# A change to a kernel

A Trainium2 kernel in raw Bass. Each change is traced through the code before it is run; then its result is given, and at the end why.

## The inputs

From the reference program:

~~~python
kernel_name = 'mk_adaln_ffn_d2_seqx_r8_da0e74'
~~~

The reference program's inputs, by name, type and shape:

~~~text
x: float32 [128, 32, 128]
fside_BxS_0: float32 [128, 32]
cond_1024: float32 [128, 128]
L0_ffn_gate_weight: float32 [8, 128]
L0_ffn_gate_bias: float32 [8]
L0_ffn_up_weights: float32 [8, 64, 128]
L0_ffn_down_weights: float32 [8, 128, 64]
L0_ffn_shared_up_weight: float32 [256, 128]
L0_ffn_shared_down_weight: float32 [128, 256]
L1_cond_Wz: float32 [256, 128]
L1_cond_bz: float32 [128]
L1_cond_Wr: float32 [256, 128]
L1_cond_br: float32 [128]
L1_cond_Wh: float32 [256, 128]
L1_cond_bh: float32 [128]
L1_cond_Wp: float32 [128, 128]
L1_cond_bp: float32 [128]
L1_ffn_ln1_w: float32 [128]
L1_ffn_ln1_b: float32 [128]
L1_ffn_w_qkv: float32 [128, 384]
L1_ffn_w_proj: float32 [128, 128]
L1_ffn_ln2_w: float32 [128]
L1_ffn_ln2_b: float32 [128]
L1_ffn_gate_w: float32 [128, 8]
L1_ffn_gate_b: float32 [8]
L1_ffn_w1: float32 [8, 128, 512]
L1_ffn_w2: float32 [8, 512, 128]
~~~

## The kernel

This version passes the check below. Parts that the changes do not touch are left out, as marked.

~~~python
import concourse.bass as bass
from concourse import mybir
from contextlib import ExitStack
F32 = mybir.dt.float32
BF16 = mybir.dt.bfloat16
I32 = mybir.dt.int32
ALU = mybir.AluOpType
ACT = mybir.ActivationFunctionType
AX = mybir.AxisListType
P = 128
B, N, D = 128, 32, 128
T = B * N
G = T // P
BG = P // N
MU, TOL, EPS, ITERS = 0.1, 1e-9, 1e-12, 31
HALF = G // 2
HB = HALF * BG
class Memory:
    def __init__(self, nc, ctx):
        self.nc, self.ctx = nc, ctx
    def sb(self, name, shape, dt=F32):
        return self.ctx.enter_context(self.nc.sbuf_tensor(name, shape, dt))
    def ps(self, name, shape, dt=F32):
        return self.ctx.enter_context(self.nc.psum_tensor(name, shape, dt))
    def sem(self, name):
        return self.ctx.enter_context(self.nc.semaphore(name))
class Chain:
    def __init__(self, eng, sem, start=0):
        self.eng, self.sem, self.n = eng, sem, start
    def step(self, ins):
        ins.then_inc(self.sem, 1)
        self.n = self.n + 1
        self.eng.wait_ge(self.sem, self.n)
def high_halves(t):
    return t[:].bitcast(BF16).rearrange("p k (m two) -> p k m two", two=2)[:, :, :, 1]
# ... lines 36 to 65 left out
def sinkhorn(nc, io, consts, K, KT, u_last, v_last, early, x_n, zeros, sorted_x, cleared):
    ident, ident_b, same_batch, own_batch, ones, neg_tol, rounds = consts
    with ExitStack() as ctx:
# ... lines 69 to 85 left out
        still = mem.sb("still", [1, 2, ITERS])
# ... lines 87 to 121 left out
            def _(pool):
                nc.gpsimd.memset(zeros[:], 0.0).then_inc(s["zeroed"], 1)
                nc.gpsimd.iota(early.prefer[:], pattern=[[-1, 8]], base=8, channel_multiplier=0,
                               allow_small_or_imprecise_dtypes=True).then_inc(early.pref, 1)
            @block.scalar
            def _(act):
                act.wait_ge(s["xt_in"], 16)
                nc.scalar.activation(KT[:], KT[:], ACT.Exp, scale=-1.0 / MU).then_inc(s["kt_exp"], 1)
                act.wait_ge(s["x_in"], 16)
                nc.scalar.activation(K[:], K[:], ACT.Exp, scale=-1.0 / MU).then_inc(s["k_exp"], 1)
                act.wait_ge(s["k_scaled"], 1)
                nc.scalar.copy(ktp[:, 0, :], KT[:]).then_inc(s["part1"], 1)
                act.wait_ge(s["k_scaled"], 2)
                nc.scalar.copy(kp[:, 0, :], K[:]).then_inc(s["part1"], 1)
            @block.tensor
            def _(pe):
                pe.wait_ge(s["ksum_ready"], 1)
                nc.tensor.matmul(ps_v[0][:, 0:B], ones[:], ktsum[:], start=True, stop=True).then_inc(s["sums_mm"], 1)
                pe.wait_ge(s["ksum_ready"], 2)
                nc.tensor.matmul(ps_v[1][:, 0:G], same_batch[:], ksum[:], start=True, stop=True).then_inc(s["sums_mm"], 1)
            @block.vector
            def _(dve):
                v = nc.vector
                c = Chain(dve, s["dve"])
                dve.wait_ge(s["kt_exp"], 1)
                v.tensor_reduce(ktsum[:], KTv, AX.X, ALU.add).then_inc(s["ksum_ready"], 1)
                dve.wait_ge(s["k_exp"], 1)
                v.tensor_reduce(ksum[:], Kv, AX.X, ALU.add).then_inc(s["ksum_ready"], 1)
                dve.wait_ge(s["sums_mm"], 1)
                c.step(v.tensor_scalar(ktinv[:], ps_v[0][:, 0:B], EPS, None, ALU.max))
                c.step(v.reciprocal(ktinv[:], ktinv[:]))
                dve.wait_ge(s["cr_in"], 32)
                c.step(v.tensor_tensor(ktinv[:], ktinv[:], c_t[:], ALU.mult))
                v.tensor_tensor(KTv, KTv, ktinv[:, :, None].broadcast_to([P, B, N]), ALU.mult).then_inc(s["k_scaled"], 1)
                dve.wait_ge(s["sums_mm"], 2)
                c.step(v.tensor_scalar(kinv[:], ps_v[1][:, 0:G], EPS, None, ALU.max))
                c.step(v.reciprocal(kinv[:], kinv[:]))
                v.tensor_tensor(Kv, Kv, kinv[:, :, None].broadcast_to([P, G, D]), ALU.mult).then_inc(s["k_scaled"], 1)
                for n, (whole, parts) in enumerate(((KT, ktp), (K, kp))):
                    dve.wait_ge(s["k_scaled"], n + 1)
                    dve.wait_ge(s["part1"], n + 1)
                    c.step(v.tensor_tensor(rest[:], whole[:], parts[:, 0, :], ALU.subtract))
                    c.step(v.tensor_copy(parts[:, 1, :], rest[:]))
                    c.step(v.tensor_tensor(parts[:, 2, :], rest[:], parts[:, 1, :], ALU.subtract))
                dve.wait_ge(s["cr_in"], 32)
                c.step(v.tensor_tensor(r_blk[:], r_t[:, :, None].broadcast_to([P, G, BG]),
                                       own_batch[:, None, :].broadcast_to([P, G, BG]), ALU.mult))
                c.step(v.tensor_copy(u3[:, 0, :], r_blk[:].rearrange("p g b -> p (g b)")))
                c.step(v.tensor_tensor(u3[:, 1, :], u3[:, 0, :], high_halves(u3)[:, 0, :], ALU.subtract))
                c.step(v.tensor_tensor(u3[:, 2, :], u3[:, 1, :], high_halves(u3)[:, 1, :], ALU.subtract))
                c.step(v.tensor_copy(u_hist[:, 0, :].rearrange("p (g b) -> p g b", b=BG),
                                     own_batch[:, None, :].broadcast_to([P, G, BG])))
                c.step(v.tensor_copy(u_hist[:, 1, :], u3[:, 0, :]))
                c.step(v.memset(v_hist[:, 0, :], 0.0))
        ends = {}
        with nc.Block() as block:
            @block.tensor
            def _(pe):
                uh, vh = high_halves(u3), high_halves(v3)
                def products(out, parts, moving, h, done):
                    for g in range(HALF):
                        gg = h * HALF + g
                        for part in range(3):
                            last = nc.tensor.matmul(out[:, 12 * g:12 * g + 12], parts[:, part, gg * P:(gg + 1) * P],
                                                    moving[:, :, gg * BG:(gg + 1) * BG],
                                                    start=part == 0, stop=part == 2)
                    last.then_inc(done, 1)
                with nc.tensor.Fori(0, ITERS) as i:
                    for h in range(2):
                        pe.wait_ge(s["u_ready"], i * 2 + h + 1)
                        products(ps_v[h], kp, uh, h, s["v_mm"])
                    for h in range(2):
                        pe.wait_ge(s["v_ready"], i * 2 + h + 1)
                        products(ps_u[h], ktp, vh, h, s["u_mm"])
            @block.vector
            def _(dve):
                v = nc.vector
                uh, vh = high_halves(u3), high_halves(v3)
                dve.sem_inc(s["u_ready"], 2)
                def scaled(ps, h, num, out3, highs, chain, done):
                    cols = slice(h * HB, (h + 1) * HB)
                    chain.step(v.tensor_reduce(tot[:, h, :], ps[:, 0:12 * HALF].rearrange("p (g k b) -> p g b k", k=3, b=BG),
                                               AX.X, ALU.add))
                    chain.step(v.tensor_scalar(den[:, h, :], tot[:, h, :], EPS, None, ALU.max))
                    if num is None:
                        chain.step(v.reciprocal(out3[:, 0, cols], den[:, h, :]))
                    else:
                        chain.step(v.reciprocal(inv[:, h, :], den[:, h, :]))
                        chain.step(v.tensor_tensor(out3[:, 0, cols], inv[:, h, :], num[:, cols], ALU.mult))
                    v.tensor_tensor(out3[:, 1, cols], out3[:, 0, cols], highs[:, 0, cols], ALU.subtract).then_inc(done, 1)
                base = 18
                r_flat = r_blk[:].rearrange("p g b -> p (g b)")
                with nc.vector.Fori(0, ITERS) as i:
                    c = Chain(dve, s["dve"], i * 14 + base)
                    for h in range(2):
                        dve.wait_ge(s["v_mm"], i * 2 + h + 1)
                        dve.wait_ge(s["v_kept"], i * 2 + h + 1)
                        scaled(ps_v[h], h, None, v3, vh, c, s["v_two"])
                    for h in range(2):
                        dve.wait_ge(s["u_mm"], i * 2 + h + 1)
                        dve.wait_ge(s["u_kept"], i * 2 + h + 1)
                        scaled(ps_u[h], h, r_flat, u3, uh, c, s["u_two"])
            @block.gpsimd
            def _(pool):
                g = nc.gpsimd
                vh, uh = high_halves(v3), high_halves(u3)
                pool.sem_inc(s["u_read"], 1)
                with nc.gpsimd.Fori(0, ITERS) as i:
                    for two, t3, high, ready in (("v_two", v3, vh, "v_ready"), ("u_two", u3, uh, "u_ready")):
                        for h in range(2):
                            cols = slice(h * HB, (h + 1) * HB)
                            pool.wait_ge(s[two], i * 2 + h + 1)
                            g.tensor_tensor(t3[:, 2, cols], t3[:, 1, cols], high[:, 1, cols],
                                            ALU.subtract).then_inc(s[ready], 1)
                        if t3 is v3:
                            pool.wait_ge(s["u_kept"], i * 2 + 2)
                            pool.wait_ge(s["u_read"], i + 1)
                            g.tensor_tensor(u_diff[:], u_hist[:, i + 1, :], u_hist[:, i, :],
                                            ALU.subtract).then_inc(s["diffed"], 1)
            @block.scalar
            def _(act):
                act.sem_inc(s["v_kept"], 2)
                act.sem_inc(s["u_kept"], 2)
                with nc.scalar.Fori(0, ITERS) as i:
                    for h in range(2):
                        cols = slice(h * HB, (h + 1) * HB)
                        act.wait_ge(s["v_two"], i * 2 + h + 1)
                        nc.scalar.copy(v_hist[:, i + 1, cols], v3[:, 0, cols]).then_inc(s["v_kept"], 1)
                    act.wait_ge(s["diffed"], i + 1)
                    nc.scalar.activation(over[:, 0, :], u_diff[:], ACT.Abs).then_inc(s["u_read"], 1)
                    act.wait_ge(s["u_read"], i + 2)
                    nc.scalar.activation(over[:, 1, :], over[:, 0, :], ACT.Relu, bias=neg_tol[:],
                                         accum_out=moved[:, bass.ds(i, 1)]).then_inc(s["judged"], 1)
                    act.wait_ge(s["judged"], i + 1)
                    for h in range(2):
                        cols = slice(h * HB, (h + 1) * HB)
                        act.wait_ge(s["u_two"], i * 2 + h + 1)
                        nc.scalar.copy(u_hist[:, i + 2, cols], u3[:, 0, cols]).then_inc(s["u_kept"], 1)
        with nc.Block() as block:
            @block.tensor
            def _(pe):
                nc.tensor.matmul(ps_v[0][0:1, 0:ITERS], ones[:, 0:1], moved[:], start=True, stop=True).then_inc(s["overs"], 1)
            @block.vector
            def _(dve):
                v = nc.vector
                c = Chain(dve, s["kdone"])
                dve.wait_ge(s["overs"], 1)
                c.step(v.tensor_scalar(still[:, 0, :], ps_v[0][0:1, 0:ITERS], 0.0, float(2 * ITERS), ALU.is_gt, ALU.mult))
                c.step(v.tensor_tensor(still[:, 1, :], still[:, 0, :], rounds[:], ALU.add))
                c.step(v.tensor_reduce(stop[:], still[:, 1, :], AX.X, ALU.min))
                c.step(v.tensor_scalar(stop_i[:], stop[:], float(ITERS), None, ALU.min))
                k = v.value_load(stop_i[0:1, 0:1], min_val=0, max_val=ITERS)
                c.step(v.tensor_reduce(u_last[:], u_hist[:, k + 1, :].rearrange("p (g b) -> p g b", b=BG), AX.X, ALU.add))
                c.step(v.tensor_tensor(v_last[:], v_hist[:, k, :], c_t[:], ALU.mult))
class EarlyWeights:
    def __init__(self, mem):
        self.wx = mem.sb("gru_wx", [P, 3, D])
        self.wh = mem.sb("gru_wh", [P, 3, D])
        self.wp = mem.sb("gru_wp", [P, D])
        self.bias = mem.sb("gru_b", [P, 4])
        self.h_in = mem.sb("h_in", [P, B])
        self.up = mem.sb("up0", [P, 6 * P])
        self.down = mem.sb("down0", [P, 6, D])
        self.gate_w = mem.sb("gate_w0", [P, 8])
        self.gate_b = mem.sb("gate_b0", [P, 8])
        self.prefer = mem.sb("prefer0", [P, 8])
        self.gru_in = mem.sem("gru_in")
        self.ffn_in = mem.sem("ffn_in")
        self.gate_in = mem.sem("gate_in")
        self.pref = mem.sem("pref")
class Schedule:
    J, JR, STEPS = 6, 4, 4
    ORDER = (4, 5, 0, 1, 2, 3)
    QS = N // STEPS
    PAIRS = QS * J
    UPS_FIRST = 12
    DOWNS_FIRST = 8
    ACT_CAP = 3
    RELUS = 3
    def __init__(self):
        ups = [("up", p) for p in range(self.UPS_FIRST, self.PAIRS)]
        downs = [("down", p) for p in range(self.DOWNS_FIRST, self.PAIRS)]
        left = []
        for k in range(max(len(ups), len(downs))):
            left += ups[k:k + 1] + downs[k:k + 1]
        self.slots = [left[3 * t:3 * t + 3] for t in range(N)]
        self.shared = [self.ORDER[p % self.J] >= self.JR for p in range(self.PAIRS)]
        self.act_at = [[] for _ in range(N)]
        self.gate_at = [[] for _ in range(N + 1)]
        self.add_at = [[] for _ in range(N)]
        waiting, carried = [], []
        for t in range(N):
            fresh = carried
            carried = []
            for k, (what, p) in enumerate(self.slots[t]):
                if what == "up":
                    (fresh if k == 0 else carried).append(p)
                elif p % self.J == self.J - 1:
                    self.add_at[t].append(p // self.J)
            waiting += [("relu", p) for p in fresh] + [("square", p) for p in fresh if not self.shared[p]]
            self.act_at[t], waiting = waiting[:self.ACT_CAP], waiting[self.ACT_CAP:]
            self.gate_at[t if t >= N - 2 * self.STEPS else t + 1] += [p for what, p in self.act_at[t] if what == ("relu" if self.shared[p] else "square")]
        assert not waiting and not carried
        lead = list(range(self.UPS_FIRST))
        late = [p for p in lead if not self.shared[p]]
        self.relus = self.count([lead] + [[p for what, p in ops if what == "relu"] for ops in self.act_at])
        self.squares = self.count([lead] + [[p for what, p in ops if what == "square"] for ops in self.act_at])
        self.late = late[self.JR:self.JR + 2]
        self.late_at = [late[self.JR + 2 + k:self.JR + 3 + k] for k in range(N)]
        self.gates = self.count([late[:self.JR + 2]] + [x + y for x, y in zip(self.late_at, self.gate_at)])
    def count(self, groups):
        order = [p for group in groups for p in group]
        return {p: k + 1 for k, p in enumerate(order)}
def plan_ffn_gru(nc, io, consts, K, KT, u_last, v_last, pt_n, x_n, x1, ys, early, w1, w2, w_ready):
    ident = consts[0]
    E, GE = 8, 4
    CH = 4
    W = 512
    CB = CH * BG
    Z, R, C = range(3)
    S = Schedule()
    J, JR, STEPS, QS, PAIRS, ORDER = S.J, S.JR, S.STEPS, S.QS, S.PAIRS, S.ORDER
    SLOTS_H = S.UPS_FIRST + 2
    wx, wh, wp, bias, h_in, up, down = early.wx, early.wh, early.wp, early.bias, early.h_in, early.up, early.down
    gate_w, gate_b, prefer = early.gate_w, early.gate_b, early.prefer
    cw_d = nc.dram_tensor("cw_d", (E, T), F32, kind="Internal").ap()
    with ExitStack() as ctx:
        mem = Memory(nc, ctx)
        scores = mem.sb("scores", [P, G, E])
        biased = mem.sb("biased", [P, G, E])
        pair_hi = mem.sb("pair_hi", [P, 2 * G, 2])
        pair_lo = mem.sb("pair_lo", [P, 2 * G, 2])
        best = mem.sb("best", [P, 2 * G])
        second = mem.sb("second", [P, 2 * G])
        third = mem.sb("third", [P, 2 * G])
        gmask = mem.sb("gmask", [P, G, 2])
        eq = mem.sb("eq", [P, G, E])
        top = mem.sb("top", [P, G])
        hot = mem.sb("hot", [P, 2, G, E])
        cw = mem.sb("cw", [P, G, E])
        relu = mem.sb("relu", [P, S.RELUS, W])
        act2 = mem.sb("act2", [P, SLOTS_H, W])
        cw_b = mem.sb("cw_b", [P, 2, JR, W])
        gate = mem.sb("gate", [P, 3, B])
        rh = mem.sb("rh", [P, B])
        zh = mem.sb("zh", [P, B])
        kept = mem.sb("kept", [P, B])
        fresh = mem.sb("fresh", [P, B])
        ps_h = [mem.ps(f"ps_h{k}", [P, W]) for k in range(2)]
        ps_y = [mem.ps(f"ps_y{k}", [P, W]) for k in range(2)]
        ps_r = mem.ps("ps_gr", [P, 512])
        ps_z = mem.ps("ps_gz", [P, 512])
        ps_c = [mem.ps(f"ps_gc{k}", [P, 512]) for k in range(2)]
        ps_p = ps_c[1]
        ps_t = ps_c
        ps_l = ps_r[:, 0:G * E].rearrange("p (g e) -> p g e", e=E)
        ps_w = (ps_z, ps_c[0], ps_c[1])
        cw_t = K[0:E, :]
        cw_nb = cw_t.rearrange("e (n b) -> e n b", b=B)
        pt_nb = pt_n[:].rearrange("p (n b) -> p n b", b=B)
        scaled, t_mm, pt_ready, turned, l_mm, scored, dve_s, weighed, w_mm, w_even, w_odd, w_out, w_back0, w_back1 = (
            mem.sem("p_" + n) for n in ("scaled", "t_mm", "pt_ready", "turned", "l_mm", "scored", "dve", "weighed", "w_mm",
                                        "w_even", "w_odd", "w_out", "w_back0", "w_back1"))
        w_back = (w_back0, w_back1)
        h_mm, y_mm, relu_done, squared, gated, y_read = (
            mem.sem("f_" + n) for n in ("h_mm", "y_mm", "relu_done", "squared", "gated", "y_read"))
        gates_mm, c_mm, p_mm, r_done, z_done, c_done, h_done, rh_done, y_done, own = (
            mem.sem("g_" + n) for n in ("gates_mm", "c_mm", "p_mm", "r_done", "z_done", "c_done", "h_done", "rh_done",
                                        "y_done", "own"))
        with nc.Block() as block:
            @block.sync
            def _(sp):
                sp.wait_ge(w_even, G // CH // 2)
                sp.wait_ge(w_odd, G // CH // 2)
                sp.dma_start(cw_d[:, 0:2 * W], cw_t[:, 0:2 * W]).then_inc(w_out, 16)
                sp.dma_start(cw_d[:, 2 * W:T], cw_t[:, 2 * W:T]).then_inc(w_out, 16)
                for q in range(QS):
                    tok = slice(q * W, (q + 1) * W)
                    sp.wait_ge(w_out, 32)
                    if q >= 2:
                        sp.wait_ge(gated, S.gates[(q - 1) * J - 1])
                    for half in range(2):
                        sp.dma_start(cw_b[half * 64:half * 64 + 64, q % 2],
                                     cw_d[:, tok].rearrange("(j h) w -> h j w", h=2)[half][None].broadcast_to([64, JR, W])
                                     ).then_inc(w_back[q % 2], 16)
                    if q == 1:
                        sp.dma_start(w1[:], io["w1"]).then_inc(w_ready, 16)
                        sp.dma_start(w2[:], io["w2"]).then_inc(w_ready, 16)
            @block.tensor
            def _(pe):
                mm = nc.tensor.matmul
                def turn_plan(c):
                    pe.wait_ge(scaled, c + 1)
                    if c >= 2:
                        pe.wait_ge(pt_ready, c - 1)
                    for gg in range(c * CH, (c + 1) * CH):
                        last = nc.tensor.transpose(ps_t[c % 2][:, (gg - c * CH) * P:(gg - c * CH + 1) * P],
                                                   K[:, gg * P:(gg + 1) * P], ident[:])
                    last.then_inc(t_mm, 1)
                def logits(c):
                    pe.wait_ge(pt_ready, c + 1)
                    for gg in range(c * CH, (c + 1) * CH):
                        last = mm(ps_l[:, gg, :], KT[:, gg * P:(gg + 1) * P], gate_w[:], start=True, stop=True)
                    last.then_inc(l_mm, 1)
                def turn_weights(c):
                    if c >= 3:
                        pe.wait_ge(w_odd if c % 2 == 0 else w_even, (c - 3) // 2 + 1)
                    for g in range(CH):
                        last = nc.tensor.transpose(ps_w[c % 3][0:E, g * P:(g + 1) * P], cw[:, c * CH + g, :], ident[:])
                    last.then_inc(w_mm, 1)
                def hidden(p):
                    q, k = divmod(p, J)
                    j = ORDER[k]
                    if p >= 2:
                        pe.wait_ge(relu_done, S.relus[p - 2])
                    mm(ps_h[p % 2][:], up[:, j * P:(j + 1) * P], pt_n[:, q * W:(q + 1) * W], start=True, stop=True).then_inc(h_mm, 1)
                def output(p):
                    q, k = divmod(p, J)
                    if k == 0 and q >= 2:
                        pe.wait_ge(y_read, q - 1)
                    if p < S.UPS_FIRST and S.shared[p]:
                        pe.wait_ge(squared, S.squares[p])
                    else:
                        pe.wait_ge(gated, S.gates[p])
                    mm(ps_y[q % 2][:], down[:, ORDER[k], :], act2[:, p % SLOTS_H, :], start=k == 0, stop=k == J - 1).then_inc(y_mm, 1)
                def ffn(slots):
                    for what, p in slots:
                        if what == "up":
                            hidden(p)
                        else:
                            output(p)
                def from_x(t):
                    if t % STEPS == 0:
                        pe.wait_ge(y_read, t // STEPS + 1)
                    if t >= 1:
                        pe.wait_ge(z_done, t)
                    mm(ps_r[:, 0:B], wx[:, R, :], x1[:, t, :], start=True, stop=False)
                    mm(ps_z[:, 0:B], wx[:, Z, :], x1[:, t, :], start=True, stop=False)
                    mm(ps_c[t % 2][:, 0:B], wx[:, C, :], x1[:, t, :], start=True, stop=False)
                pe.wait_ge(early.gate_in, 32)
                for c in range(G // CH):
                    turn_plan(c)
                    if c >= 1:
                        logits(c - 1)
                logits(G // CH - 1)
                pe.wait_ge(early.ffn_in, 48)
                pe.wait_ge(turned, G // CH)
                for p in range(S.UPS_FIRST):
                    hidden(p)
                for p in (0, 1):
                    output(p)
                pe.wait_ge(weighed, 1)
                pe.wait_ge(scored, 1)
                for c in range(G // CH):
                    turn_weights(c)
                for p in range(2, S.DOWNS_FIRST):
                    output(p)
                pe.wait_ge(early.gru_in, 80)
                from_x(0)
                for t in range(N):
                    q, k = divmod(t, STEPS)
                    slots = S.slots[t]
                    if k == 0:
                        if q >= 1:
                            pe.wait_ge(h_done, q)
                        h = h_in[:]
                    else:
                        pe.wait_ge(y_done, t)
                        h = ys[:, t - 1, :]
                    mm(ps_r[:, 0:B], wh[:, R, :], h, start=False, stop=True).then_inc(gates_mm, 1)
                    mm(ps_z[:, 0:B], wh[:, Z, :], h, start=False, stop=True).then_inc(gates_mm, 1)
                    ffn(slots[:1])
                    pe.wait_ge(rh_done, t + 1)
                    mm(ps_c[t % 2][:, 0:B], wh[:, C, :], rh[:], start=False, stop=True).then_inc(c_mm, 1)
                    if t + 1 < N:
                        from_x(t + 1)
                    ffn(slots[1:2])
                    if k == STEPS - 1 and q < QS - 1:
                        pe.wait_ge(y_done, t + 1)
                        mm(ps_p[:, 0:B], wp[:], ys[:, t, :], start=True, stop=True).then_inc(p_mm, 1)
                    ffn(slots[2:])
            @block.scalar
            def _(act):
                fn = nc.scalar.activation
                def rectify(p):
                    act.wait_ge(h_mm, p + 1)
                    if p >= S.RELUS:
                        before = p - S.RELUS
                        if before in S.squares:
                            act.wait_ge(squared, S.squares[before])
                        else:
                            act.wait_ge(gated, S.gates[before])
                    fn(relu[:, p % S.RELUS, :], ps_h[p % 2][:], ACT.Relu).then_inc(relu_done, 1)
                def square(p):
                    act.wait_ge(relu_done, S.relus[p])
                    if p >= SLOTS_H:
                        act.wait_ge(y_mm, p - SLOTS_H + 1)
                    fn(act2[:, p % SLOTS_H, :], relu[:, p % S.RELUS, :], ACT.Square).then_inc(squared, 1)
                def ffn(ops):
                    for what, p in ops:
                        if what == "relu":
                            rectify(p)
                        else:
                            square(p)
                for c in range(G // CH):
                    act.wait_ge(pt_ready, c + 1)
                    nc.scalar.copy(pt_nb[:, :, c * CB:(c + 1) * CB].rearrange("p n b -> p b n"),
                                   KT[:, c * CH * P:(c + 1) * CH * P].rearrange("p (b n) -> p b n", n=N)).then_inc(turned, 1)
                act.wait_ge(l_mm, G // CH)
                fn(scores[:], ps_l, ACT.Sigmoid).then_inc(scored, 1)
                for p in range(S.UPS_FIRST):
                    rectify(p)
                    square(p)
                for c in range(0, G // CH, 2):
                    act.wait_ge(w_mm, c + 1)
                    nc.scalar.copy(cw_nb[:, :, c * CB:(c + 1) * CB],
                                   ps_w[c % 3][0:E, :].rearrange("e (b n) -> e n b", n=N)).then_inc(w_even, 1)
                act.wait_ge(early.gru_in, 80)
                for t in range(N):
                    q, k = divmod(t, STEPS)
                    act.wait_ge(gates_mm, t * 2 + 1)
                    fn(gate[:, R, :], ps_r[:, 0:B], ACT.Sigmoid, bias=bias[:, R:R + 1]).then_inc(r_done, 1)
                    act.wait_ge(gates_mm, t * 2 + 2)
                    fn(gate[:, Z, :], ps_z[:, 0:B], ACT.Sigmoid, bias=bias[:, Z:Z + 1]).then_inc(z_done, 1)
                    act.wait_ge(c_mm, t + 1)
                    fn(gate[:, C, :], ps_c[t % 2][:, 0:B], ACT.Tanh, bias=bias[:, C:C + 1]).then_inc(c_done, 1)
                    ops = S.act_at[t]
                    if k == STEPS - 1 and q < QS - 1:
                        ffn(ops[:1])
                        act.wait_ge(p_mm, q + 1)
                        fn(h_in[:], ps_p[:, 0:B], ACT.Tanh, bias=bias[:, 3:4]).then_inc(h_done, 1)
                        ffn(ops[1:])
                    else:
                        ffn(ops)
            @block.vector
            def _(dve):
                v = nc.vector
                tt = v.tensor_tensor
                def gating(p):
                    q, k = divmod(p, J)
                    here = act2[:, p % SLOTS_H, :]
                    if S.shared[p]:
                        dve.wait_ge(relu_done, S.relus[p])
                        if p >= SLOTS_H:
                            dve.wait_ge(y_mm, p - SLOTS_H + 1)
                        r = relu[:, p % S.RELUS, :]
                        tt(here, r, r, ALU.mult).then_inc(gated, 1)
                    else:
                        dve.wait_ge(squared, S.squares[p])
                        dve.wait_ge(w_back[q % 2], 32 * (q // 2) + 32)
                        tt(here, here, cw_b[:, q % 2, ORDER[k], :], ALU.mult).then_inc(gated, 1)
                def add(q):
                    dve.wait_ge(y_mm, (q + 1) * J)
                    tt(x1[:, q * STEPS:(q + 1) * STEPS, :].rearrange("p n b -> p (n b)"), ps_y[q % 2][:],
                       x_n[:, q * W:(q + 1) * W], ALU.add).then_inc(y_read, 1)
                Kv = K[:].rearrange("p (g m) -> p g m", m=D)
                for c in range(G // CH + 1):
                    if c < G // CH:
                        tt(Kv[:, c * CH:(c + 1) * CH, :], Kv[:, c * CH:(c + 1) * CH, :],
                           u_last[:, c * CH:(c + 1) * CH, None].broadcast_to([P, CH, D]), ALU.mult).then_inc(scaled, 1)
                    if c >= 1:
                        b = c - 1
                        dve.wait_ge(t_mm, b + 1)
                        tt(KT[:, b * W:(b + 1) * W].rearrange("p (b n) -> p b n", n=N),
                           ps_t[b % 2][:].rearrange("p (b n) -> p b n", n=N),
                           v_last[:, b * CB:(b + 1) * CB, None].broadcast_to([P, CB, N]), ALU.mult).then_inc(pt_ready, 1)
                c = Chain(dve, dve_s)
                dve.wait_ge(early.pref, 1)
                dve.wait_ge(early.gate_in, 32)
                dve.wait_ge(scored, 1)
                c.step(tt(biased[:], scores[:], gate_b[:, None, :].broadcast_to([P, G, E]), ALU.add))
                quad = biased[:].rearrange("p g (q h w) -> p (g q) h w", q=2, w=2)
                c.step(tt(pair_hi[:], quad[:, :, :, 0], quad[:, :, :, 1], ALU.max))
                c.step(tt(pair_lo[:], quad[:, :, :, 0], quad[:, :, :, 1], ALU.min))
                c.step(tt(best[:], pair_hi[:, :, 0], pair_hi[:, :, 1], ALU.max))
                c.step(tt(second[:], pair_hi[:, :, 0], pair_hi[:, :, 1], ALU.min))
                c.step(tt(third[:], pair_lo[:, :, 0], pair_lo[:, :, 1], ALU.max))
                c.step(tt(second[:], second[:], third[:], ALU.max))
                c.step(tt(best[:], best[:], second[:], ALU.add))
                gs = best[:].rearrange("p (g q) -> p g q", q=2)
                c.step(tt(gmask[:, :, 0], gs[:, :, 0], gs[:, :, 1], ALU.is_ge))
                c.step(tt(gmask[:, :, 1], gs[:, :, 0], gs[:, :, 1], ALU.is_lt))
                c.step(tt(biased[:].rearrange("p g (q w) -> p (g q) w", q=2),
                          biased[:].rearrange("p g (q w) -> p (g q) w", q=2),
                          gmask[:].rearrange("p g q -> p (g q)")[:, :, None].broadcast_to([P, 2 * G, GE]), ALU.mult))
                for n in range(2):
                    c.step(v.tensor_reduce(top[:], biased[:], AX.X, ALU.max))
                    c.step(tt(eq[:], biased[:], top[:, :, None].broadcast_to([P, G, E]), ALU.is_equal))
                    c.step(tt(eq[:], eq[:], prefer[:, None, :].broadcast_to([P, G, E]), ALU.mult))
                    c.step(v.tensor_reduce(top[:], eq[:], AX.X, ALU.max))
                    c.step(tt(hot[:, n], eq[:], top[:, :, None].broadcast_to([P, G, E]), ALU.is_equal))
                    if n == 0:
                        c.step(v.scalar_tensor_tensor(out=biased[:], in0=hot[:, 0], scalar=-1e30, in1=biased[:],
                                                      op0=ALU.mult, op1=ALU.add))
                c.step(tt(hot[:, 0], hot[:, 0], hot[:, 1], ALU.add))
                c.step(tt(cw[:], hot[:, 0], scores[:], ALU.mult))
                c.step(v.tensor_reduce(top[:], cw[:], AX.X, ALU.add))
                c.step(v.tensor_scalar(top[:], top[:], 1e-20, None, ALU.add))
                c.step(v.reciprocal(top[:], top[:]))
                v.scalar_tensor_tensor(out=cw[:], in0=cw[:], scalar=2.5, in1=top[:, :, None].broadcast_to([P, G, E]),
                                       op0=ALU.mult, op1=ALU.mult).then_inc(weighed, 1)
                for b in range(1, G // CH, 2):
                    dve.wait_ge(w_mm, b + 1)
                    v.tensor_copy(cw_nb[:, :, b * CB:(b + 1) * CB],
                                  ps_w[b % 3][0:E, :].rearrange("e (b n) -> e n b", n=N)).then_inc(w_odd, 1)
                dve.wait_ge(early.ffn_in, 48)
                for p in range(2, J):
                    gating(p)
                add(0)
                for p in S.late:
                    gating(p)
                dve.wait_ge(early.gru_in, 80)
                c = Chain(dve, own)
                for t in range(N):
                    q, k = divmod(t, STEPS)
                    dve.wait_ge(r_done, t + 1)
                    if k == 0:
                        if q >= 1:
                            dve.wait_ge(h_done, q)
                        h = h_in[:]
                    else:
                        dve.wait_ge(y_done, t)
                        h = ys[:, t - 1, :]
                    tt(rh[:], gate[:, R, :], h, ALU.mult).then_inc(rh_done, 1)
                    dve.wait_ge(z_done, t + 1)
                    c.step(tt(zh[:], gate[:, Z, :], h, ALU.mult))
                    c.step(tt(kept[:], h, zh[:], ALU.subtract))
                    dve.wait_ge(c_done, t + 1)
                    c.step(tt(fresh[:], gate[:, Z, :], gate[:, C, :], ALU.mult))
                    tt(ys[:, t, :], kept[:], fresh[:], ALU.add).then_inc(y_done, 1)
                    for p in S.late_at[t] + S.gate_at[t]:
                        gating(p)
                    for n in S.add_at[t]:
                        add(n)
class NormStats:
    def __init__(self, mem, name):
        self.six = mem.sb(name + "_six", [P, N, 6])
        self.mean = mem.sb(name + "_mean", [P, N])
        self.var = mem.sb(name + "_var", [P, N])
        self.a = mem.sb(name + "_a", [P, N])
        self.root = mem.sb(name + "_root", [P, N])
        self.rstd = mem.sb(name + "_rstd", [P, N])
    def variance(self, v, c):
        s = self.six
        c.step(v.tensor_tensor(self.mean[:], s[:, :, 1], s[:, :, 4], ALU.add))
        c.step(v.tensor_tensor(self.a[:], s[:, :, 1], s[:, :, 4], ALU.subtract))
        c.step(v.tensor_tensor(self.a[:], self.a[:], self.a[:], ALU.mult))
        c.step(v.tensor_scalar(self.a[:], self.a[:], 0.25, LN_EPS, ALU.mult, ALU.add))
        c.step(v.tensor_tensor(self.var[:], s[:, :, 2], s[:, :, 5], ALU.add))
        c.step(v.tensor_scalar(self.mean[:], self.mean[:], 0.5, None, ALU.mult))
        c.step(v.scalar_tensor_tensor(out=self.var[:], in0=self.var[:], scalar=1.0 / D, in1=self.a[:],
                                      op0=ALU.mult, op1=ALU.add))
    def inverse_root(self, v, c):
        c.step(v.reciprocal(self.rstd[:], self.root[:]))
        c.step(v.tensor_tensor(self.a[:], self.rstd[:], self.rstd[:], ALU.mult))
        c.step(v.tensor_tensor(self.a[:], self.a[:], self.var[:], ALU.mult))
        c.step(v.tensor_scalar(self.a[:], self.a[:], -0.5, 1.5, ALU.mult, ALU.add))
        c.step(v.tensor_tensor(self.rstd[:], self.rstd[:], self.a[:], ALU.mult))
LN_EPS = 1e-5
TC = 4
CHUNKS = N // TC
def norm_first(nc, io, consts, ys, y_nat, xn_t):
    ident = consts[0]
    with ExitStack() as ctx:
        mem = Memory(nc, ctx)
        st = NormStats(mem, "ln1")
        wb = mem.sb("ln1_wb", [P, 2])
        xh = mem.sb("ln1_xh", [P, N, D])
        ps_n = [mem.ps(f"ps_n{k}", [P, TC * D]) for k in range(2)]
        ps_x = [mem.ps(f"ps_x{k}", [P, TC * B]) for k in range(2)]
        wb_in, y_mm, y_out, stats, own, rooted, xh_done, x_mm, x_out = (
            mem.sem("a_" + n) for n in ("wb_in", "y_mm", "y_out", "stats", "own", "rooted", "xh_done", "x_mm", "x_out"))
        with nc.Block() as block:
            @block.sync
            def _(sp):
                sp.dma_start(wb[:], io["ln1_wb"]).then_inc(wb_in, 16)
            @block.tensor
# ... lines 699 to 745 left out
def attention(nc, io, consts, xn_t, o_t):
    ident = consts[0]
    CB = 8
    NC = B // CB
    GR = CB // BG
    J, R, DK = 4, 4, 8
    CT = CB * N
    SCALE = 1.0 / float(DK) ** 0.5
# ... lines 754 to 778 left out
            def _(sp):
                sp.dma_start(w_qkv[:].rearrange("p k d -> p (k d)"), io["w_qkv"]).then_inc(w_in, 16)
# ... lines 781 to 799 left out
                def project(c):
                    x = xn_t[:, bass.ds(c * CB, CB), :]
                    mm(ps_qk[:, 0, :], w_qkv[:, 0, :], x, start=True, stop=True)
                    mm(ps_qk[:, 1, :], w_qkv[:, 1, :], x, start=True, stop=True)
                    mm(ps_v[:, 0:CT], w_qkv[:, 2, :], x, start=True, stop=True).then_inc(qkv_mm, 1)
                def scores(c):
                    pe.wait_ge(qk_out, c + 1)
                    pe.wait_ge(sub_done, c + 1)
                    pe.sem_inc(begun, 1)
                    for n in range(CB * R):
                            g, q, r = n // 16, (n + n // 4) % 4, n % 4
                            b = g * BG + q
                            rows = slice(32 * r, 32 * r + 32)
                            last = mm(ps_s[32 * q:32 * q + 32, r, g * P:(g + 1) * P], qs[rows, b, :],
                                      km[rows, b].rearrange("p j n -> p (j n)"), start=True, stop=True)
                    last.then_inc(s_mm, 1)
                def turn(c, k):
                    pe.wait_ge(norm_done, c + 1)
                    pe.wait_ge(o_out, c + 1)
                    pe.wait_ge(t_out, c * GR + 2)
                    for g, bank in enumerate((ps_t, ps_o)):
                        for j in range(J):
                            last = nc.tensor.transpose(bank[:, j * P:(j + 1) * P],
                                                       prob[:, k, g * J + j].rearrange("p r n -> p (r n)"), ident[:])
                        last.then_inc(t_mm, 1)
                def mix(c, k):
                    pe.wait_ge(t_out, c * GR + 2 + GR)
                    pe.wait_ge(v_out, c + 1)
                    for b in range(CB):
                        g, q = divmod(b, BG)
                        for j in range(J):
                            last = mm(ps_o[32 * j:32 * j + 32, b * N:(b + 1) * N],
                                      vb[:, k, b, j].rearrange("p r d -> p (r d)"),
                                      prob_t[:, g, j, q * N:(q + 1) * N], start=True, stop=True)
                    last.then_inc(o_mm, 1)
                def body(c, k, before, after):
                    scores(c)
                    if before:
                        turn(c - 1, 1 - k)
                    if after:
                        pe.wait_ge(v_out, c + 1)
                        project(c + 1)
                    if before:
                        mix(c - 1, 1 - k)
# ... lines 844 to 861 left out
                def heads_apart(c):
                    act.wait_ge(qkv_mm, c + 1)
                    nc.scalar.copy(qs[:].rearrange("p b n -> p (b n)"), ps_qk[:, 0, :])
                    for j in range(J):
                        last = fn(km[:, :, j, :], ps_qk[:, 1, :].rearrange("p (b n) -> p b n", n=N), ACT.Copy,
                                  scale=head_mask[:, j:j + 1])
                    last.then_inc(qk_out, 1)
                def turned(c):
                    for g, bank in enumerate((ps_t, ps_o)):
                        act.wait_ge(t_mm, c * GR + g + 1)
                        nc.scalar.copy(prob_t[:, g].rearrange("p j n -> p (j n)"), bank[:]).then_inc(t_out, 1)
                def output(c):
                    act.wait_ge(o_mm, c + 1)
                    nc.scalar.copy(o_t[:, :, bass.ds(c * CB, CB)].rearrange("p n b -> p b n"),
                                   ps_o[:, 0:CT].rearrange("p (b n) -> p b n", n=N)).then_inc(o_out, 1)
                def body(c, k, before, after):
                    act.wait_ge(sub_done, c + 2)
                    e = prob[:, k].rearrange("p a r n -> p (a r n)")
                    fn(e, e, ACT.Exp, scale=SCALE).then_inc(exp_done, 1)
                    if before:
                        turned(c - 1)
                    if after:
                        heads_apart(c + 1)
                    if before:
                        output(c - 1)
# ... lines 887 to 903 left out
                def place_v(c, k):
                    dve.wait_ge(qkv_mm, c + 1)
                    for r in range(R):
                        rows = slice(32 * r, 32 * r + 32)
                        last = v.transpose(vb[rows, k, :, :, r, :].rearrange("p b j d -> p (b j) d"),
                                           ps_v[rows, 0:CT].rearrange("p (a d) -> p a d", d=DK))
                    last.then_inc(v_out, 1)
# ... lines 911 to 937 left out
E_MOE, HID = 8, 4 * D
TILES = T // P + E_MOE - 1
SLOTS = TILES * P
def project_and_route(nc, io, consts, o_t, x2, xh, slot_i, expert_i, ln2_wb):
    ident, ones = consts[0], consts[4]
    E = E_MOE
    with ExitStack() as ctx:
# ... lines 945 to 950 left out
        before = mem.sb("before", [P, P])
# ... lines 952 to 957 left out
        hot = mem.sb("hot1", [P, N, E])
        count = mem.sb("count1", [P, E, N])
        seen = mem.sb("seen1", [P, E, N])
        tiles = mem.sb("tiles1", [P, E])
# ... lines 962 to 975 left out
        with nc.Block() as block:
            @block.sync
            def _(sp):
                sp.dma_start(w_proj[:], io["w_proj"]).then_inc(w_in, 16)
                sp.dma_start(gate_w[:], io["gate_w1"]).then_inc(w_in, 16)
                sp.dma_start(gate_b[:], io["gate_b1"].broadcast_to([P, E])).then_inc(w_in, 16)
                sp.dma_start(ln2_wb[:], io["ln2_wb"]).then_inc(w_in, 16)
            @block.gpsimd
            def _(pool):
                g = nc.gpsimd
                c = Chain(pool, made)
                c.step(g.iota(prefer[:], pattern=[[-1, E]], base=E, channel_multiplier=0,
                              allow_small_or_imprecise_dtypes=True))
                c.step(g.iota(tile_no[:], pattern=[[1, TILES]], base=0, channel_multiplier=0,
                              allow_small_or_imprecise_dtypes=True))
                c.step(g.memset(before[:], 1.0))
                c.step(g.affine_select(out=before[:], in_=before[:], compare_op=ALU.is_ge, fill=0.0, base=-1,
                                       pattern=[[1, P]], channel_multiplier=-1))
                c.step(g.memset(restart[:], 1.0))
                c.step(g.memset(restart[:, :, 0], 0.0))
# ... lines 996 to 1025 left out
            def _(act):
                act.wait_ge(stats, 1)
                nc.scalar.activation(st.root[:], st.var[:], ACT.Sqrt).then_inc(rooted, 1)
                act.wait_ge(w_in, 64)
                for c in range(CHUNKS):
                    act.wait_ge(x_mm, c + 1)
                    if c >= 2:
                        act.wait_ge(l_mm, c - 1)
                    nc.scalar.activation(xn[:, c % 2, :], ps_x[c % 2][:], ACT.Identity, scale=ln2_wb[:, 0:1],
                                         bias=ln2_wb[:, 1:2]).then_inc(xn_out, 1)
            @block.vector
            def _(dve):
# ... lines 1038 to 1065 left out
                dve.wait_ge(r_mm, 2)
                c.step(v.tensor_copy(count[:], ps_c[:].rearrange("p t e -> p e t")))
                c.step(v.tensor_tensor_scan(out=seen[:].rearrange("p e t -> p (e t)"),
                                            data0=restart[:].rearrange("p e t -> p (e t)"),
                                            data1=count[:].rearrange("p e t -> p (e t)"),
                                            initial=0.0, op0=ALU.mult, op1=ALU.add))
                c.step(v.tensor_scalar(tiles_i[:], seen[:, :, N - 1], float(P - 1), None, ALU.add))
# ... lines 1073 to 1077 left out
                c.step(v.tensor_scalar(first_slot[:], first_slot[:], float(P), None, ALU.mult))
                c.step(v.tensor_tensor(seen[:], seen[:], count[:], ALU.subtract))
                c.step(v.tensor_tensor(seen[:], seen[:], first_slot[:, :, None].broadcast_to([P, E, N]), ALU.add))
                c.step(v.tensor_tensor(eq[:], ps_r[:], seen[:].rearrange("p e t -> p t e"), ALU.add))
# ... lines 1082 to 1088 left out
def experts(nc, io, consts, x1, x2, xh, slot_i, expert_i, ln2_wb, w1, w2, w_ready, sorted_x, sorted_y, cleared):
    ident = consts[0]
    Q = HID // P
    LEAD = 3
# ... lines 1093 to 1110 left out
            def _(pool):
                pool.wait_ge(cleared, 16)
                for t in range(N):
                    nc.gpsimd.indirect_dma_start(sorted_x, bass.IndirectOffsetOnAxis(ap=slot_i[:, t:t + 1], axis=0),
                                                 xh[:, t, :], None).then_inc(sent, 16)
                pool.wait_ge(stored0, 16 * ((TILES + 1) // 2) + 16)
                pool.wait_ge(stored1, 16 * (TILES // 2) + 16)
                pool.wait_ge(sent, 16 * N)
                for t in range(N):
                    nc.gpsimd.indirect_dma_start(xh[:, t, :], None, sorted_y,
                                                 bass.IndirectOffsetOnAxis(ap=slot_i[:, t:t + 1], axis=0)).then_inc(fetched, 16)
# ... lines 1122 to 1124 left out
                def load(d, k):
                    sp.wait_ge(x_mm, d + 1)
                    sp.dma_start(xt[:, k, :], sorted_x[bass.ds(d * P, P), :]).then_inc(loaded[k], 16)
                def store(d, k):
                    sp.wait_ge(y_out, d + 3)
                    sp.dma_start(sorted_y[bass.ds(d * P, P), :], yb[:, k, :]).then_inc(stored[k], 16)
# ... lines 1131 to 1143 left out
                def turn(d, k, i):
                    pe.wait_ge(loaded[k], i * 16 + 16)
                    pe.wait_ge(x_out, d + 1)
                    nc.tensor.transpose(ps_x[k][:, 0:P], xt[:, k, :], ident[:]).then_inc(x_mm, 1)
                def up(d, k):
                    e = pe.value_load(expert_i[0:1, bass.ds(d, 1)], min_val=0, max_val=E_MOE - 1)
                    pe.wait_ge(x_out, d + 3)
                    pe.wait_ge(h_out, d + 1)
                    mm(ps_h[k][:], x_t[:, k, :], w1[:, bass.ds(e * HID, HID)], start=True, stop=True).then_inc(h_mm, 1)
                def turn_hidden(d, k):
                    pe.wait_ge(h_out, d + 3)
                    pe.wait_ge(t_out, d + 1)
                    for q in range(Q):
                        last = nc.tensor.transpose(ps_t[k][:, q * P:(q + 1) * P], hid[:, k, q * P:(q + 1) * P], ident[:])
                    last.then_inc(t_mm, 1)
                def down(d, k):
                    e = pe.value_load(expert_i[0:1, bass.ds(d, 1)], min_val=0, max_val=E_MOE - 1)
                    pe.wait_ge(t_out, d + 3)
                    pe.wait_ge(y_out, d + 1)
                    for q in range(Q):
                        last = mm(ps_y[k][:, 0:D], hid_t[:, k, q * P:(q + 1) * P], w2[:, bass.ds(e * (Q * D) + q * D, D)],
                                  start=q == 0, stop=q == Q - 1)
                    last.then_inc(y_mm, 1)
                def body(d, k, i, lo, hi):
                    if hi:
                        turn(d + 1, 1 - k, i + k)
                    up(d, k)
                    if lo:
                        down(d - 1, 1 - k)
                    turn_hidden(d, k)
# ... lines 1174 to 1191 left out
                def body(d, k):
                    act.wait_ge(x_mm, d + 3)
                    fn(x_t[:, k, :], ps_x[k][:, 0:P], ACT.Identity, scale=ln2_wb[:, 0:1],
                       bias=ln2_wb[:, 1:2]).then_inc(x_out, 1)
                    act.wait_ge(h_mm, d + 1)
                    fn(hid[:, k, :], ps_h[k][:], ACT.Gelu_apprx_tanh).then_inc(h_out, 1)
# ... lines 1198 to 1213 left out
                def body(d, k, i):
                    dve.wait_ge(t_mm, d + 1)
                    v.tensor_copy(hid_t[:, k, :], ps_t[k][:]).then_inc(t_out, 1)
                    dve.wait_ge(y_mm, d + 1)
                    dve.wait_ge(stored[k], i * 16 + 16)
                    v.tensor_copy(yb[:, k, :], ps_y[k][:, 0:D]).then_inc(y_out, 1)
# ... lines 1220 to 1235 left out
            def _(sp):
                for c in range(CHUNKS):
                    sp.dma_start(io["out"].rearrange("b t d -> b (t d)")[:, c * TC * D:(c + 1) * TC * D],
                                 x2[:, c * TC:(c + 1) * TC, :].rearrange("p t d -> p (t d)")).then_inc(out_done, 16)
                sp.wait_ge(out_done, 16 * CHUNKS)
def adaln_ffn(nc, io):
    with ExitStack() as ctx:
# ... lines 1243 to 1255 left out
        sorted_x = nc.dram_tensor("sorted_x", (SLOTS, D), F32, kind="Internal").ap()
        sorted_y = nc.dram_tensor("sorted_y", (SLOTS, D), F32, kind="Internal").ap()
# ... lines 1258 to 1272 left out
def kernel(**inputs):
# ... lines 1274 to 1306 left out
    io = {k[3:]: nc.dram_tensor(k, v.shape, F32, kind="ExternalInput").ap() for k, v in laid.items()}
    io["out"] = nc.dram_tensor("out", (B, N, D), F32, kind="ExternalOutput").ap()
# ... lines 1309 to 1311 left out
~~~

## The check

Each version is built for the chip and then run in the instruction-level simulator with its race detector on. The run must end, and the outputs must be finite and agree with the reference within bounds. A version can fail by a data race, a semaphore race, a deadlock, NaN or inf, wrong values, a read of memory that it has not written, or a refusal by the build. The simulator fills memory that was never written with NaN and refuses most reads of bytes that still belong to an earlier tile.

## Change 1, to the kernel above

~~~diff
--- before.py
+++ after.py
@@ -490,12 +490,11 @@
                         h = ys[:, t - 1, :]
                     mm(ps_r[:, 0:B], wh[:, R, :], h, start=False, stop=True).then_inc(gates_mm, 1)
                     mm(ps_z[:, 0:B], wh[:, Z, :], h, start=False, stop=True).then_inc(gates_mm, 1)
-                    ffn(slots[:1])
+                    ffn(slots[:2])
                     pe.wait_ge(rh_done, t + 1)
                     mm(ps_c[t % 2][:, 0:B], wh[:, C, :], rh[:], start=False, stop=True).then_inc(c_mm, 1)
                     if t + 1 < N:
                         from_x(t + 1)
-                    ffn(slots[1:2])
                     if k == STEPS - 1 and q < QS - 1:
                         pe.wait_ge(y_done, t + 1)
                         mm(ps_p[:, 0:B], wp[:], ys[:, t, :], start=True, stop=True).then_inc(p_mm, 1)
~~~

### Trace

1. The diff, TensorE stream of `plan_ffn_gru`, loop over t.
- Hunk line 1: `ffn(slots[:1])` becomes `ffn(slots[:2])`, so slot 1 is issued before `pe.wait_ge(rh_done, t + 1)`.
- Hunk line 2: `ffn(slots[1:2])` after `from_x(t + 1)` is removed. Its waits (`relu_done`, `y_read`, `gated`, `squared`) move up with it. Banks touched: `ps_h`, `ps_y`. No new shape, operand or space.

2. The schedule. PAIRS = 48. `ups` runs 12..47 (36), `downs` 8..47 (40). `left` index 2k is up(12+k) and 2k+1 is down(8+k) up to index 71; indices 72..75 are downs 44..47.
- t=0: up12, down8, up13
- t=1: down9, up14, down10
- t=2: up15, down11, up16
- t=3: down12, up17, down13
- t=2m: up(12+3m), down(8+3m), up(13+3m)
- t=2m+1: down(9+3m), up(14+3m), down(10+3m)
- t=24: downs 44, 45, 46; t=25: down47.
Up to t=23 the moved slot is down(8+3m) on even t and up(14+3m) on odd t; at t=24 it is down45. The order among FFN matmuls is unchanged, so the `h_mm` and `y_mm` counts keep their meaning.

3. What may the moved slot wait for? It now precedes the C matmul that increments `c_mm` to t+1. ScalarE runs `act_at[t]` only after `act.wait_ge(c_mm, t + 1)`. VectorE runs the gatings and adds of step t only after `dve.wait_ge(c_done, t + 1)`. So the slot can only depend on work of step t-1 or earlier.

4. ScalarE lists. p is shared when p%6 is 0 or 1. An up in slot 0 goes to `fresh`; ups in slots 1 and 2 are carried to t+1.
- t=0: fresh [12], shared: act_at[0] = relu12. Carried 13.
- t=1: fresh [13]: relu13. Carried 14.
- t=2: fresh [14, 15]: waiting relu14, relu15, square14, square15. The cap of 3 leaves square15.
- t=3: square15, relu16, square16. Carried 17.
- t=4: fresh [17, 18]: relu17, relu18, square17.
- t=5: relu19. Step 6 repeats step 2 with p+6.

5. Odd t: `hidden(p)` waits `pe.wait_ge(relu_done, S.relus[p - 2])`.
- t=1: up14 needs relu12, in act_at[0].
- t=3: up17 needs relu15, in act_at[2].
- t=5: up20 needs relu18, in act_at[4].
- t=23: up47 needs relu45. At t=22 fresh is [44, 45], and relu45 is second, inside the cap.
Each is in step t-1. Can that relu itself block? `rectify(15)` waits for `h_mm` ≥ 16, given by slot 0 of t=2. It also waits for `gated` of p=12, since 12 is not in `S.squares`. relu12 at t=0 puts gating(12) in gate_at[1], which follows `c_done` ≥ 2. All of these come before step 3's C matmul. `rectify(18)` waits for square15 at step 3. No cycle appears on odd steps.

6. Even t: `output(p)` waits `gated` ≥ `S.gates[p]`. late = [2,3,4,5,8,9,10,11]; `S.late` = [8, 9]; late_at[0] = [10], late_at[1] = [11].
- t=0: down8 needs gating(8), issued before the loop. It waits for square8 (lead) and `w_back[1]` ≥ 32; that DMA waits only on `w_out`. Free of step 0.
- t=2: down11 needs gating(11), VectorE step 1.
- t=4: down14: square14 at step 2, so gate_at[3]. Inside, `w_back[0]` ≥ 64 needs the q=2 DMA, which waits `gated` ≥ `S.gates[5]` = 4, met before the loop.
- t=6: down17: square17 at step 4, gate_at[5].
- t=8: down20: square20 at step 6, gate_at[7]. The q=3 DMA waits gates[11], step 1.
- t=22: down41: square41 at step 20, gate_at[21].
- t=24: down45: square45 at step 23; 23 < 24, so gate_at[24]. This one is in step 24 itself.

7. Following t=24. At t=22 waiting is relu44, relu45, square44, square45, and square45 spills. act_at[23] = square45, relu46, square46 (up46 is slot 2 of t=22). The rule is `t if t >= N - 2 * self.STEPS else t + 1`, with threshold 32 − 8 = 24. For t=23 the index is 24, so gate_at[24] starts with [45, 46]. At t=24 fresh is [47], so relu47 and square47 add 47 to gate_at[24].
slots[24] = left[72:75] = down44, down45, down46. Slot 0, down44, needs gate_at[23], which is met. Slot 1, down45, waits `gated` ≥ `S.gates[45]`.
- gating(45) sits in `for p in S.late_at[t] + S.gate_at[t]` at t=24, behind `dve.wait_ge(c_done, 25)`.
- `c_done` reaches 25 from the Tanh behind `act.wait_ge(c_mm, 25)`.
- `c_mm` reaches 25 from the C matmul of t=24, which now follows the wait for `S.gates[45]` on TensorE.
Before the change that matmul preceded slot 1. Now the three engines form a closed cycle. Only VectorE increments `gated`, in program order, so no other increment meets the wait.

8. Is there an earlier fault? No moved down has p%6 = 0, so the `y_read` wait does not arise. Every moved matmul keeps its own waits on `relu_done` or `gated`. It writes `ps_h` or `ps_y`, separate tensors from the `ps_r`, `ps_z` and `ps_c` groups it crosses. The waits that slot 1 formerly placed ahead of later instructions are now met earlier in the stream, and those instructions stay behind them. The crossed C matmul and `from_x` gain waits and lose none.

9. Weighing. Steps 0 to 23 run through, and no race shows before then. At t=24 the cycle of step 7 holds on every schedule. The run is expected to hang with TensorE waiting on `gated` for down45.

Verdict before the run: it deadlocks (chance of passing: 2 in 100).

### Result

The version deadlocked.

~~~text
DeadlockException: Deadlock detected!
simulate(): machine quiescent with 43 timeline(s) still parked — deadlock:
  core 0 I-1269: parked on SemWait { wait: SyncWait { sync_type: semaphore, id: 151, ant_name: Some("f_gated"), wait_mode: sem_ge_imm, wait_value: Some(42), wait_reg: None }, receive_overhead_ns: 29 }
  core 0 I-1763: parked on SemWait { wait: SyncWait { sync_type: semaphore, id: 154, ant_name: Some("g_c_mm"), wait_mode: sem_ge_imm, wait_value: Some(25), wait_reg: None }, receive_overhead_ns: 8 }
  core 0 I-2339: parked on SemWait { wait: SyncWait { sync_type: semaphore, id: 158, ant_name: Some("g_c_done"), wait_mode: sem_ge_imm, wait_value: Some(25), wait_reg: None }, receive_overhead_ns: 7 }
[cut]
~~~

## Trying a fix

Step 7 found this cycle: TensorE parks on `f_gated` 42, which is `S.gates[45]`; ScalarE parks on `g_c_mm` 25 and VectorE on `g_c_done` 25. Step 23's gatings must run in step 23, so only the schedule's threshold moves and slot 1 stays early.

~~~diff
--- before.py
+++ after.py
@@ -321,5 +321,5 @@
             waiting += [("relu", p) for p in fresh] + [("square", p) for p in fresh if not self.shared[p]]
             self.act_at[t], waiting = waiting[:self.ACT_CAP], waiting[self.ACT_CAP:]
-            self.gate_at[t if t >= N - 2 * self.STEPS else t + 1] += [p for what, p in self.act_at[t] if what == ("relu" if self.shared[p] else "square")]
+            self.gate_at[t if t >= N - 2 * self.STEPS - 1 else t + 1] += [p for what, p in self.act_at[t] if what == ("relu" if self.shared[p] else "square")]
         assert not waiting and not carried
         lead = list(range(self.UPS_FIRST))
~~~

`gate_at[23]` becomes [44, 45, 46] and `gate_at[24]` [47]; the order and every `S.gates` number stay. The new risk is VectorE waiting in step 23 for square46, which follows `p_mm` and relu46. That needs `y_done` 24, given before the gatings, and gating(43) from step 22, so no cycle forms. A race elsewhere in the moved stream seems unlikely, since each matmul keeps its waits. Chance of passing: 93 in 100.

The patched version passed the check.

The pass confirms that the cycle is gone and that no second fault lay behind it in the simulator; the patched version was not run on a chip. The patch cures the fault with the change whole. It gives up some slack: VectorE waits for square46 before step 24's `rh`, though only gating(45) was needed early. "must run in step 23" is too strong: issuing slot 1 of t=24 after the C matmul would also do.

## Why change 1 failed

The rule comes from the code: a wait placed before step t's C matmul may depend only on work that does not wait for that matmul, either itself or behind an earlier wait on its engine. The original kernel was protected by issuing slot 1 after it.

A chip would hang too (not run): the cycle is in explicit waits, and the Trainium skill, "Debugging Trainium Hangs", lists unsatisfiable semaphore waits as a cause of hangs.

The trace in hindsight. Step 7 decided it: it followed down45 through `gate_at[24]` back to TensorE. It left `S.gates[45]` uncounted; the value is 42, since 48 pairs less the 4 shared lead pairs give 44 gatings, of which the last three are 45, 46, 47.

The failing run reached step 24 with no race reported. The patched version keeps slot 1 early at every t and passed, which bears out steps 5, 6 and 8 in the simulator. No step rested on left-out lines, and no second fault was named.

To carry over. When an instruction that carries a wait is moved ahead of an increment on the same engine, find for every loop trip the trip in which the awaited increment is issued, and test whether it sits behind the crossed increment. Run the tail trips by hand where a schedule switches rule, as at `t >= N - 2 * self.STEPS`.
